# A change to a kernel

A Trainium2 kernel in Tile. Each change is traced through the code before it is run; then its result is given, and at the end why.

## The kernel

This version passes the check below. Parts that the changes do not touch are left out, as marked.

~~~python
from contextlib import ExitStack
import concourse.bass as bass
import concourse.tile as tile
from concourse import mybir
from concourse._compat import with_exitstack
F32 = mybir.dt.float32
AF = mybir.ActivationFunctionType
ALU = mybir.AluOpType
PSUM = bass.MemoryType.PSUM
NL = 4
C = 64
K = 3
EPS = 1e-8
SCALE = 1.0 / float((C * K**2) ** 0.5)
BLUR2 = [x / 32.0 for x in (1.0, 6.0, 15.0, 20.0, 15.0, 6.0, 1.0)]
@with_exitstack
def kernel_body(
    ctx: ExitStack,
    tc: tile.TileContext,
    x: bass.AP,
    x_ends: bass.AP,
    params_s: bass.AP,
# ... lines 23 to 25 left out
):
    nc = tc.nc
    NP, P, NXC = x.shape
    B = 2 * NP
    NQ = B // 4
    HB = B // 2
    NT = 9
    T, Bo = slice(0, C), slice(C, P)
    HALF = (T, Bo)
    nc_v, nc_a, nc_g = nc.vector, nc.scalar, nc.gpsimd
    ctx.enter_context(tc.manual_schedule())
    const = ctx.enter_context(tc.tile_pool(name="const", bufs=1))
    setup = ctx.enter_context(tc.tile_pool(name="setup", bufs=2))
    wd_pool = ctx.enter_context(tc.tile_pool(name="wd_pool", bufs=4))
    s_pool = ctx.enter_context(tc.tile_pool(name="s_pool", bufs=4))
    r_pool = ctx.enter_context(tc.tile_pool(name="r_pool", bufs=2))
    wf_pool = ctx.enter_context(tc.tile_pool(name="wf_pool", bufs=3))
    tpool = ctx.enter_context(tc.tile_pool(name="tpool", bufs=2))
    mpool = ctx.enter_context(tc.tile_pool(name="mpool", bufs=1))
    gpool = ctx.enter_context(tc.tile_pool(name="gpool", bufs=1))
    opool = ctx.enter_context(tc.tile_pool(name="opool", bufs=2))
    ps_conv = ctx.enter_context(tc.tile_pool(name="ps_conv", bufs=2, space=PSUM))
    ps_w = ctx.enter_context(tc.tile_pool(name="ps_w", bufs=1, space=PSUM))
    ps_y = ctx.enter_context(tc.tile_pool(name="ps_y", bufs=1, space=PSUM))
    NM = 2 * C
    N1 = 16
    PS = NM + N1 + 2 * NL
    par_s = const.tile([P, PS + NM + B - N1], F32, name="par_s")
    KC = K * C
    par = const.tile([P, 8 * KC + C], F32, name="par")
# ... lines 56 to 66 left out
    def mwT(l):
        at = C * (l - 2) if l >= 2 else PS + C * l
        return par_s[:, at : at + C]
    def styT(bs):
        at = NM if bs.stop <= N1 else PS + NM - N1
        return par_s[:, at + bs.start : at + bs.stop]
    def weights(at):
        return par[:, at : at + KC].rearrange("i (k o) -> i k o", k=K)
# ... lines 75 to 77 left out
    NX = 2
    PL = NXC // 3
    Xs = [const.tile([P, 2, NXC], F32, name=f"X{i}") for i in range(NX)]
    def load(q, planes=slice(0, 3)):
        if q < NQ:
            at = slice(planes.start * PL, planes.stop * PL)
            for c in range(2):
                nc.sync.dma_start(Xs[q % NX][:, c, at], x[2 * q + c, :, at])
    one = const.tile([P, 1], F32, name="one")
    eps = const.tile([P, 1], F32, name="eps")
    Z = const.tile([P, 384], F32, name="Z")
    E = const.tile([P, NT, C], F32, name="E")
    w1s = const.tile([P, K + 1, K, C], F32, name="w1s")
# ... lines 91 to 96 left out
    Xe = const.tile([P, B, 8], F32, name="Xe")
    def unit(pool, name):
        if pool is ps_w:
            return [pool.tile([P, 512], F32, tag=f"u{r}", name=f"{name}_{r}") for r in range(2)]
        t = pool.tile([P, 2, 512], F32, tag="u", name=name)
        return [t[:, r, :] for r in range(2)]
    NB = 340
    Y = ps_y.tile([P, 2, 512], F32, name="Y")
    def zeros_to_y(sets, n, start=True):
        for i in range(sets):
            rows = HALF[i % 2]
            for cols in HALF:
                nc.tensor.matmul(
                    Y[cols, i % 2, :n],
                    Z[rows, :C],
                    Z[rows, :n],
                    start=start,
                    stop=True,
                    skip_group_check=not start,
                )
    sc, ssq, var, dm, nw = (
        const.tile([P, NL, B], F32, name=n) for n in ("sc", "ssq", "var", "dm", "nw")
    )
    wsq = const.tile([P, NL, K, C], F32, name="wsq")
    q2 = const.tile([P, NL, C], F32, name="q2")
    mbs = const.tile([P, NL], F32, name="mbs")
    def by_layer(ps, bs):
        n = bs.stop - bs.start
        return ps[:, : NL * n].rearrange("c (l b) -> c l b", l=NL)
    def mod_matmul(bs, ps, ls=range(NL)):
        for l in ls:
            for cols in HALF:
                nc.tensor.matmul(
                    by_layer(ps, bs)[cols, l], mwT(l), styT(bs), start=True, stop=True
                )
    def mod_scale(bs, src, ls):
        m = mbs[:, ls, None].to_broadcast([P, ls.stop - ls.start, bs.stop - bs.start])
        nc_v.scalar_tensor_tensor(
            sc[:, ls, bs], by_layer(src, bs)[:, ls], SCALE, m, op0=ALU.mult, op1=ALU.add
        )
    def mod_by_layer(bs, src, dst, f):
        for l in range(NL):
            nc_a.activation(
                dst[:, l, bs], by_layer(src, bs)[:, l], f, bias=mbs[:, l : l + 1], scale=SCALE
            )
    def mod_square(bs, ls=slice(0, NL)):
        nc_v.tensor_mul(ssq[:, ls, bs], sc[:, ls, bs], sc[:, ls, bs])
    def q2_sum(ls):
        nc_v.tensor_add(q2[T, ls], wsq[T, ls, 0, :], wsq[T, ls, 1, :])
        nc_v.tensor_add(q2[T, ls], q2[T, ls], wsq[T, ls, 2, :])
    def var_matmul(bs, ps, ls=range(NL), start=True):
        for l in ls:
            first = start if isinstance(start, bool) else l == start[0]
            for cols in HALF:
                nc.tensor.matmul(
                    by_layer(ps, bs)[cols, l],
                    q2[T, l, :],
                    ssq[T, l, bs],
                    start=first,
                    stop=True,
                    skip_group_check=not first,
                )
    def var_root(bs, src, ls=slice(0, NL), dst=None, eng=nc_a):
        src = by_layer(src, bs)[:, ls]
        dst = dm[:, ls, bs] if dst is None else dst
        nc_a.activation(dst, src, AF.Abs_reciprocal_sqrt, bias=eps)
        if eng is nc_a:
            nc_a.activation(var[:, ls, bs], src, AF.Identity, bias=eps)
        else:
            eng.tensor_scalar(var[:, ls, bs], src, EPS, None, op0=ALU.add)
    d2 = const.tile([P, 16], F32, name="d2")
    n2 = const.tile([P, 16], F32, name="n2")
    def newton(v, y, n):
        nc_v.tensor_mul(n, y, v)
        nc_v.scalar_tensor_tensor(n, n, -0.5, y, op0=ALU.mult, op1=ALU.mult)
        nc_v.scalar_tensor_tensor(y, n, 1.5, y, op0=ALU.add, op1=ALU.mult)
    def first_inverse(bs, src):
        var_root(bs, src, slice(2, 3), d2[:, None], nc_v)
        newton(var[:, 2, bs], d2, n2)
    def var_newton(bs, ls=slice(0, NL)):
        newton(var[:, ls, bs], dm[:, ls, bs], nw[:, ls, bs])
    ALT, ODD, DOWN = slice(0, 4, 2), slice(1, 4, 2), (slice(3, 4), slice(1, 2))
    tA, tB, tC, t0, t0b, t0c, t3, td, tb = (
        const.tile([P, NQ, 2], F32, name=n) for n in ("tA", "tB", "tC", "t0", "t0b", "t0c", "t3", "td", "tb")
# ... lines 181 to 194 left out
    def table_A(bs, d):
        table(nc_v, tA, bs, slice(0, 4, 3), slice(1, 3), sc[:, 3, bs], d)
    def table_B(bs):
        table(nc_g, tB, bs, ALT, DOWN, sc[:, 2, bs], sc[:, 1, bs])
    def table_0(bs):
        table(nc_g, t0, bs, ALT, ODD, sc[:, 0, bs], 1.0)
    def table_0_kinds():
        for t, f in ((t0b, 1.0 / 3.0), (t0c, -2.0)):
            nc_g.tensor_scalar_mul(t, t0, f)
    def table_C(bs, eng=nc_g):
        table(eng, tC, bs, slice(0, 2), slice(2, 4), dm[:, 1, bs], dm[:, 0, bs])
    def table_3(bs):
        table(nc_g, t3, bs, ALT, ODD, dm[:, 3, bs], var[:, 3, bs])
        table(nc_g, td, bs, slice(0, 2), slice(2, 4), dm[:, 3, bs], 1.0)
    def table_b(bs):
        table(nc_g, tb, bs, slice(0, 2), slice(2, 4), oc[:, bs], 1.0)
    def blur_scale(ks):
        for i in ks:
            nc_a.activation(w1s[:, i], w1r, AF.Copy, scale=BLUR2[i])
# ... lines 214 to 236 left out
    def blur_copy(ps, engs):
        for r, (i, j) in enumerate(((0, 5), (5, NT))):
            dst, src = E[:, i:j].rearrange("c e i -> c (e i)"), ps[r][:, : (j - i) * C]
            if engs[r] is nc_a:
                nc_a.copy(dst, src)
            else:
                engs[r].tensor_copy(dst, src)
# ... lines 244 to 246 left out
    def scaled_copy(eng, dst, src, f):
        if eng is nc_a:
            nc_a.activation(dst, src, AF.Copy, scale=f)
        else:
            eng.tensor_scalar(dst, src, f, None, op0=ALU.mult)
    w3x = const.tile([P, 5, C], F32, name="w3x")
    w2n = const.tile([P, 2, C], F32, name="w2n")
    En = const.tile([P, 4, C], F32, name="En")
    def split_weights():
        nc_g.tensor_copy(w3x[:, :K], w3)
        nc_g.tensor_add(w3x[:, K:], w3[:, : K - 1], w3[:, 1:])
        nc_g.tensor_add(w2n, woi[2][:, : K - 1], woi[2][:, 1:])
        nc_g.tensor_scalar_mul(w2n, w2n, -1.0)
    def negated_taps():
        nc_g.tensor_scalar_mul(En, E[:, 1:8:2], -1.0)
    DIRECT = 3
    def scale3(q, engs=(nc_a, nc_a)):
        wd = []
        src = w3 if q < DIRECT else w3x
        n = src.shape[1]
        for j in range(2):
            t = wd_pool.tile([P, 5, C], F32, tag="wd", name=f"wd{q}_{j}")
            scaled_copy(engs[j], t[:, :n], src, tA[:, q, j : j + 1])
            wd.append(t)
        chain[q] = wd
    def tap_matmul(ps, wd, at, n, weight, taps, first=False, last=False):
        for r, rows in enumerate(HALF):
            for c, cols in enumerate(HALF):
                nc.tensor.matmul(
                    ps[r][cols, at * C : (at + n) * C],
                    weight[rows],
                    wd[c if r == 0 else 1 - c][rows, taps],
                    start=first,
                    stop=last,
                    skip_group_check=True,
                )
    def s_tiles(q):
        t = s_pool.tile([P, 2, 8, C], F32, tag="S", name=f"S{q}")
        return [t[:, r] for r in range(2)], t
    def flat(t):
        return t.rearrange("c a o -> c (a o)")
    EVEN = slice(0, K, 2)
    plain = set()
    def stage1(q, pool=None, engs=(nc_a, nc_a), between=None):
        wd = chain[q]
        ps = unit(pool or ps_w, f"psS{q}")
        plain.add(q)
        for k in range(K):
# ... lines 295 to 302 left out
    def stage1_a(q, ps=None):
        ps = ps or unit(ps_w, f"psS{q}")
        wd = chain[q]
        tap_matmul(ps, wd, 3, 2, woi[2][:, 0, :], EVEN, first=True)
        tap_matmul(ps, wd, 4, 2, woi[2][:, 2, :], EVEN)
        tap_matmul(ps, wd, 2, 1, woi[2][:, 1, :], slice(1, 2))
        st, t = s_tiles(q)
        for r in range(2):
            src = ps[r][:, 2 * C : 6 * C].rearrange("c (a o) -> c a o", o=C)
            scaled_copy(nc_a, st[r][:, 0:7:2], src, tB[:, q, r : r + 1])
        chain[q] = wd, ps, st, t
    def stage1_b(q, eng=nc_v):
# ... lines 315 to 317 left out
        for r in range(2):
# ... lines 319 to 324 left out
            )
        if eng is not nc_v:
            eng.tensor_add(t[:, :, 4], t[:, :, 4], t[:, :, 0])
        chain[q] = st
        whole[q] = t
    SHARED = 5, 6
    pshare = const.tile([P, 2, 2, C], F32, name="pshare")
# ... lines 332 to 334 left out
    def tap_differences():
        d = Ed[:, :4].rearrange("c (a b) o -> c a b o", a=2)
        for b in range(2):
            nc_g.tensor_sub(d[:, :, b], E[:, 4 * b : 4 * b + 5 : 4], E[:, 2:7:4])
        nc_g.tensor_sub(Ed[:, 4:], En[:, 1:4:2], En[:, 2:3].to_broadcast([P, 2, C]))
    def share_sums(q):
        t = whole[q]
        nc_v.tensor_add(t[:, :, 1:8:6], t[:, :, 2:4], t[:, :, 4:6])
    def chain_matmul(dst, weight, st, slots, last=False):
        for r, rows in enumerate(HALF):
            for c, cols in enumerate(HALF):
                nc.tensor.matmul(
                    dst[r][cols],
                    weight[rows],
                    st[c if r == 0 else 1 - c][rows, slots, :],
                    start=False,
                    stop=last,
                    skip_group_check=True,
                )
    def share(q, ps):
        p12, p34 = (blocks(ps, slice(i, i + 1)) for i in SHARED)
        chain_matmul(p12, E[:, 2], chain[q], slice(1, 2))
        chain_matmul(p34, E[:, 6], chain[q], slice(1, 2))
        chain_matmul(p34, En[:, 2], chain[q], slice(7, 8))
    def share_out(q, ps):
        for r, src in enumerate(blocks(ps, slice(SHARED[0], SHARED[1] + 1))):
            nc_a.copy(pshare[:, r], src)
    def share_copy(q):
        ps = unit(ps_w, f"psR{q}")
        for r in range(2):
            nc_a.copy(
                ps[r][:, 2 * C : 6 * C].rearrange("c (a b o) -> c a b o", a=2, b=2),
                pshare[:, r, :, None, :].to_broadcast([P, 2, 2, C]),
            )
        shared_ps[q] = ps
# ... lines 370 to 392 left out
    def stage2(q, pool=None, engs=(nc_a, nc_a), between=None):
        st = chain[q]
        shared = q in shared_ps
        ps = stage2_rest(q) if shared else unit(pool or ps_w, f"psR{q}")
        for n, e in enumerate(() if shared else (-2, -1, 0, 1, 2, 3, 4, 5, 6)):
            if e % 2 == 0:
# ... lines 399 to 415 left out
        t = r_pool.tile([P, 2, 10, C], F32, tag="R", name=f"R{q}")
# ... lines 417 to 420 left out
    TAPS = slice(0, 9, 3), slice(1, 9, 3), slice(2, 9, 3)
    def tap(kind, g):
        return K * g + kind
    def new_w(q):
        Wq[q] = (
            wf_pool.tile([P, 9, 2, C], F32, tag="Wf", name=f"Wf{q}"),
            wf_pool.tile([P, 3, K, 2, C], F32, tag="H", name=f"H{q}"),
        )
    def tap_shares():
        nc_g.tensor_sub(Wd[:, 0], woi[0][:, 0, :], woi[0][:, 1, :])
        nc_g.tensor_sub(Wd[:, 1], woi[0][:, 2, :], woi[0][:, 1, :])
    def blocks(ps, at):
        return [b.rearrange("c (a o) -> c a o", o=C)[:, at, :] for b in ps]
    def same_row(dst, weight, t, slots, first=False, last=False):
        for r, rows in enumerate(HALF):
            for c, cols in enumerate(HALF):
                nc.tensor.matmul(
                    dst[r][cols],
                    weight[rows],
                    t[rows, c, slots, :],
                    start=first,
                    stop=last,
                    skip_group_check=True,
                )
    def w_by_group(q, r):
        return Wq[q][0][:, :, r].rearrange("c (g k) o -> c g k o", k=K)
    def stage3_out(q, ps, kinds, engs=(nc_a, nc_a)):
        for r in range(2):
            n = len(kinds)
            src = ps[r][:, : n * K * C].rearrange("c (g k o) -> c g k o", k=n, o=C)
            dst = w_by_group(q, r)[:, :, kinds[0] : kinds[0] + n]
            scaled_copy(engs[r], dst, src, t0[:, q, r : r + 1])
    def r_sums(q, eng):
        t = chain[q]
        for r in (slice(0, 2),) if eng is nc_v else PAIR:
            eng.tensor_add(t[:, r, 7:10], t[:, r, 0:6:2], t[:, r, 1:7:2])
    shared_w = {}
    def stage3_b(q, ps, ahead):
# ... lines 459 to 466 left out
        for i, (at, weight, slots) in enumerate(plan):
            if ahead and i == len(plan) - 1:
                share(ahead, ps)
            same_row(blocks(ps, at), weight, t, slots, i == 0, i == len(plan) - 1)
# ... lines 471 to 494 left out
    def stage3(q, part, pool=None, engs=(nc_a, nc_a)):
        t = chain[q]
        ps = unit(pool or ps_w, f"psW{q}_{part}")
        if part == 0:
            new_w(q)
# ... lines 500 to 519 left out
    def identity(q):
        for r in range(2):
            nc_a.activation(x3[:, r], idn3, AF.Copy, scale=t3[:, q, r : r + 1])
    def residual(q, made):
        W = Wq[q][0]
        if made:
            v = W[:, tap(1, 1)]
            nc_v.tensor_add(v, v, x3)
            return
        for r in range(2):
            v = W[:, tap(1, 1), r, :]
            nc_v.scalar_tensor_tensor(v, idn3, t3[:, q, r : r + 1], v, op0=ALU.mult, op1=ALU.add)
    def sum_of(out, x, f, y, op=ALU.add):
        nc_v.scalar_tensor_tensor(out, x, f, y, op0=ALU.mult, op1=op)
    def taps(q):
        W, H_ = Wq[q]
        merged = (*(W[:, i] for i in TAPS), *(H_[:, i] for i in range(3)))
        return [t.rearrange("c g r o -> c g (r o)") for t in merged]
    def combine_a(q, made=False):
        chain.pop(q)
        a, b, c, h1, h2, h3 = taps(q)
        sum_of(h1, c, -2.0, a)
        residual(q, made)
        sum_of(h3, h1, 1.0 / 6.0, b)
    def combine_b(q, steps=range(3)):
        a, b, c, h1, h2, h3 = taps(q)
        plan = (h2, c, -0.5, a), (h1, b, -3.0, h2, ALU.subtract), (h2, h2, -1.0 / 3.0, b)
        for i in steps:
            sum_of(*plan[i])
    NJ = NB + 2
    Ts = {}
    Gs = {}
    A = {}
    SLOT = {0: ("T04", 0), 4: ("T04", 1), 1: ("T12", 0), 2: ("T12", 1), 3: ("T3", 0)}
    BOTH_PAIRS = slice(0, 2)
    PAIR = slice(0, 1), slice(1, 2)
    def plane(buf, i, pairs=BOTH_PAIRS):
        at = PL * (2 - i) if i < 3 else PL * 2 + 1
        return buf[:, pairs, at : at + NJ]
    def t_tile(q, tag):
        if (q, tag) not in Ts:
            Ts[q, tag] = tpool.tile([P, 2, 1 + (tag != "T3"), PL], F32, tag=tag, name=f"{tag}_{q}")
        return Ts[q, tag]
    def g_tile(q):
        if q not in Gs:
            Gs[q] = gpool.tile([P, 2, 3 * PL], F32, tag="G", name=f"G{q}")
        return Xs[q % NX], Gs[q]
    def in3(q, pairs=BOTH_PAIRS):
        if q < NQ:
            X, t = Xs[q % NX], t_tile(q, "T3")
            nc_v.tensor_sub(t[:, pairs, 0, :NJ], plane(X, 3, pairs), plane(X, 1, pairs))
    def in_g01(q, pairs=BOTH_PAIRS):
        if q < NQ:
            X, g = g_tile(q)
            sum_of(g[:, pairs, PL:], X[:, pairs, : 2 * PL], 0.5, X[:, pairs, PL:], ALU.subtract)
    def in_g2(q, pairs=BOTH_PAIRS):
        if q < NQ:
            X, g = g_tile(q)
            sum_of(plane(g, 2, pairs), plane(X, 3, pairs), 0.5, plane(X, 2, pairs), ALU.subtract)
    def in1(q, eng):
        if q < NQ:
            t, g = t_tile(q, "T12"), Gs[q]
            eng.tensor_add(t[:, :, 0, :NJ], plane(g, 2), plane(g, 1))
    def in2(q, eng):
        if q < NQ:
            t, g = t_tile(q, "T12"), Gs[q]
            eng.tensor_sub(t[:, :, 1, :NJ], plane(g, 2), plane(g, 1))
    def in04(q, pairs=BOTH_PAIRS):
        if q < NQ:
            t, g = t_tile(q, "T04"), Gs[q]
            a, b = g[:, pairs, :NJ], g[:, pairs, 2 * PL : 2 * PL + NJ]
            both = lambda v, step: bass.AP(
                v.tensor, v.offset, [*(list(d) for d in v.ap[:-1]), [step, 2], [1, NJ]]
            )
            nc_v.tensor_sub(t[:, pairs, :, :NJ], both(a, PL), both(b, 1))
    def product(q, m, ps, groups=range(K)):
        W, H_ = Wq[q]
        tag, i = SLOT[m]
        for g in groups:
            for s, rows in enumerate(HALF):
                for c, cols in enumerate(HALF):
# ... lines 601 to 604 left out
                    nc.tensor.matmul(
                        ps[s][cols, :NB],
                        w,
                        Ts[q, tag][rows, c, i, g : g + NB],
                        start=(g == 0 and m == 3),
                        stop=(g == K - 1),
                        skip_group_check=True,
                    )
    def m_tile(tag, q, bufs=1):
        return mpool.tile([P, 2, NB], F32, tag=tag, name=f"{tag}_{q}", bufs=bufs)
    m3c, y1w = {}, {}
    def parts(q):
        if isinstance(A[q], list):
            return [(slice(s, s + 1), A[q][s][:, None, :NB]) for s in range(2)]
        return [(slice(0, 2), A[q][:, :, :NB])]
    def banks(q):
        return A[q] if isinstance(A[q], list) else [A[q][:, s] for s in range(2)]
    Y_banks = [Y[:, s] for s in range(2)]
    def open_a(q):
        A[q] = ps_conv.tile([P, 2, 512], F32, tag="u", name=f"psA{q}")
        return banks(q)
    def conv3(q, pool=None):
        if pool:
            A[q] = unit(pool, f"psA{q}")
        elif q not in A:
            open_a(q)
        product(q, 3, banks(q))
    def copy_m3(q):
        m3c[q] = m_tile("m3", q)
        for s, a in parts(q):
            nc_a.copy(m3c[q][:, s], a)
    def conv1(q, *groups):
        product(q, 1, banks(q), groups or range(K))
    def sum1(q):
        y1w[q] = m_tile("y1", q, 2)
        for s, a in parts(q):
            sum_of(y1w[q][:, s], a, 2.0, m3c[q][:, s])
    def conv2(q, *groups):
        product(q, 2, banks(q), groups or range(K))
    def sum2(q, steps=(0, 1), wide=True):
        if 0 in steps:
            m3 = m3c.pop(q)
            whole = parts(q) if wide else [(s, a[:, :NB]) for s, a in enumerate(banks(q))]
            for s, a in whole:
                sum_of(Y[:, s, :NB], m3[:, s], 3.0, a)
        for s, a in parts(q) if 1 in steps else ():
            nc_v.tensor_sub(y1w[q][:, s], y1w[q][:, s], a)
    def conv4(q, *groups):
        product(q, 4, Y_banks, groups or range(K))
    def conv0(q, *groups):
        product(q, 0, banks(q), groups)
    os = {}
    def output(q, i, s, eng=nc_a):
        if q not in os:
            os[q] = opool.tile([P, 2, K, NB], F32, tag="o", name=f"o{q}")
        d3, add = td[:, q, s : s + 1], tb[:, q, s : s + 1]
        src = (banks(q)[s][:, :NB], y1w[q][:, s], Y[:, s, :NB])[i]
        dst = os[q][:, s, i]
        if eng is nc_a:
            nc_a.activation(dst, src, AF.Identity, bias=add, scale=d3)
        else:
            eng.tensor_scalar(dst, src, d3, add, op0=ALU.mult, op1=ALU.add)
    def store(q, s, planes=slice(0, K), queue=nc.sync):
        queue.dma_start(
            out[q, :, s, planes.start * NB : planes.stop * NB],
            os[q][:, s, planes].rearrange("c i j -> c (i j)"),
        )
    raw = const.tile([P, 512], F32, name="raw")
    WIDE = 6
    ends_ps = {}
    def slot(matmuls, n, ps, wide=WIDE):
        matmuls(ps)
        ends_ps[0] = ps, max(n, wide)
    def last(i, n, j):
        ps, w = ends_ps[0]
        return ps[i][:, : n * w].rearrange("c (b j) -> c b j", b=n)[:, :, :j]
    a1, b1s, c0f, c2f, Da, oc = (
        const.tile([P, B], F32, name=n) for n in ("a1", "b1s", "c0f", "c2f", "Da", "oc")
    )
    wsum = const.tile([P, 3, C], F32, name="wsum")
    cc = [const.tile([P, B], F32, name=f"cc{l}") for l in range(2)]
    def weight_sums(*layers):
        for i in layers:
            w = (woi[1], wio[2], wio[3])[i]
            nc_g.tensor_add(wsum[:, i, :], w[:, 0, :], w[:, 1, :])
            nc_g.tensor_add(wsum[:, i, :], wsum[:, i, :], w[:, 2, :])
    w0s = [woi[0]] + [const.tile([P, K, C], F32, name=f"w0s{i}") for i in range(2)]
    idn3 = const.tile([P, C], F32, name="idn3")
    x3 = const.tile([P, 2, C], F32, name="x3")
    def scaled_weights():
        for t, f in zip(w0s[1:], (1.0 / 3.0, -2.0)):
            nc_g.tensor_scalar_mul(t, woi[0], f)
        nc_g.tensor_scalar_mul(idn3, idn, 1.0 / 3.0)
    def vector_a1(bs):
        nc_g.tensor_mul(a1[:, bs], sc[:, 2, bs], sc[:, 1, bs])
    def vector_Da(bs):
        nc_g.tensor_mul(Da[:, bs], sc[:, 3, bs], dm[:, 2, bs])
    def with_bias(dst, v, l, bs):
        n = bs.stop - bs.start
        nc_g.tensor_mul(dst[:, bs], v[:, bs], bb[:, l : l + 1].to_broadcast([P, n]))
    def vector_c0(bs):
        with_bias(c0f, dm[:, 1], 0, bs)
    def vector_b1(bs):
        with_bias(b1s, sc[:, 2], 1, bs)
    def vector_c2(bs):
        with_bias(c2f, sc[:, 3], 2, bs)
    def const_matmul(l, bs, ps):
        src = c0f if l == 0 else cc[l - 1]
        for cols in HALF:
            nc.tensor.matmul(
                ps[cols, : bs.stop - bs.start], wsum[T, l, :], src[T, bs], start=True, stop=True
            )
    def const_of(l, bs):
        n = bs.stop - bs.start
        at = NB + 4 + l * n
        return Y[:, 0, at : at + n]
    def var_of(bs):
        return Y[:, 0, NB + 4 + 3 * (bs.stop - bs.start) :]
    def const_first(l, bs):
        src = c0f if l == 0 else cc[l - 1]
        for cols in HALF:
            nc.tensor.matmul(
                const_of(l, bs)[cols],
                wsum[T, l, :],
                src[T, bs],
                start=False,
                stop=True,
                skip_group_check=True,
            )
    def const_rest(l, bs, src):
        src = src[:, : bs.stop - bs.start]
        if l == 2:
            nc_v.tensor_mul(oc[:, bs], src, dm[:, 3, bs])
            nc_v.tensor_scalar(oc[:, bs], oc[:, bs], bb[:, 3:4], None, op0=ALU.add)
        else:
            add, f = ((b1s, 2.0), (c2f, 1.0))[l]
            nc_v.tensor_mul(cc[l][:, bs], src, (a1, Da)[l][:, bs])
            nc_v.scalar_tensor_tensor(
                cc[l][:, bs], add[:, bs], f, cc[l][:, bs], op0=ALU.mult, op1=ALU.add
            )
    Xm = const.tile([P, B, 8], F32, name="Xm")
    Xs0 = [Xm[:, :HB], Xm[:, HB:]]
    a0, c0, a2, c2 = (const.tile([P, HB], F32, name=n) for n in ("a0", "c0", "a2", "c2"))
    g1 = const.tile([P, 6, C], F32, name="g1")
    Ye = [const.tile([P, HB, 8], F32, name=f"Ye{s}") for s in range(2)]
    Ue = [const.tile([P, HB, 11], F32, name=f"Ue{s}") for s in range(2)]
    Ve = [const.tile([P, HB, 12], F32, name=f"Ve{s}") for s in range(2)]
    Oe = const.tile([P, B, 3], F32, name="Oe")
    def zeros():
        for t in Ye:
            nc_g.memset(t[:, :, 0:1], 0.0)
            nc_g.memset(t[:, :, 7:8], 0.0)
        for t in Ue:
            nc_g.memset(t[:, :, 0:1], 0.0)
            nc_g.memset(t[:, :, 10:11], 0.0)
        for t in Ve:
            nc_g.memset(t[:, :, 0:2], 0.0)
            nc_g.memset(t[:, :, 10:12], 0.0)
        nc_g.memset(g1, 0.0)
    def spread(t, n):
        return t[:, :, None].to_broadcast([P, t.shape[1], n])
    def blurred(g, src, k1, k3, part):
        for b, f in list(enumerate((k1, k3, k3, k1)))[2 * part : 2 * part + 2]:
            dst = g[:, b : b + K, :]
            nc_v.scalar_tensor_tensor(dst, src, f, dst, op0=ALU.mult, op1=ALU.add)
    def setup_x(h):
        bs = slice(h * HB, (h + 1) * HB)
        nc_v.tensor_tensor(Xm[:, bs], Xe[:, bs], spread(sc[:, 0, bs], 8), op=ALU.mult)
    def setup0():
        for rows, bs in ((T, slice(0, HB)), (Bo, slice(HB, B))):
            nc_v.tensor_mul(a0[rows], dm[rows, 1, bs], dm[rows, 0, bs])
            nc_v.tensor_copy(c0[rows], c0f[rows, bs])
    def setup1(part):
        blurred(g1, woi[1], 0.25, 0.75, part)
    def setup3():
        for rows, bs in ((T, slice(0, HB)), (Bo, slice(HB, B))):
            nc_v.tensor_copy(a2[rows], Da[rows, bs])
            nc_v.tensor_copy(c2[rows], c2f[rows, bs])
# ... lines 783 to 798 left out
    def ends0(ps):
        ends_matmul(
            ps, 6, K, lambda i, r, c: wio[0][:, i, :], lambda i, r, c, m: Xs0[c][:, :, i : i + m]
        )
    def rest0():
        for s in range(2):
            dst = Ye[s][:, :, 1:7]
            nc_v.tensor_tensor(dst, last(s, HB, 6), spread(a0, 6), op=ALU.mult)
    def add0(s):
        dst = Ye[s][:, :, 1:7]
        nc_v.tensor_tensor(dst, dst, spread(c0, 6), op=ALU.add)
    def ends1(part):
        n = 5 - part
        def weight(i, r, c):
            return g1[:, 2 * i + (part if c == 0 else 1 - part), :]
        def moving(i, r, c, m):
            col = 2 - i + (c + part if c else 0)
            return Ye[c][:, :, col : col + m]
        return lambda ps: ends_matmul(ps, n, K, weight, moving)
    def rest1(part):
        n = 5 - part
        for h in range(2):
            bs = slice(h * HB, (h + 1) * HB)
            dst = Ue[h][:, :, 1 + part : 10 : 2]
            nc_v.tensor_tensor(dst, last(h, HB, n), spread(a1[:, bs], n), op=ALU.mult)
    def rest1_bias(h):
        bs = slice(h * HB, (h + 1) * HB)
        dst = Ue[h][:, :, 1:10]
        nc_v.scalar_tensor_tensor(
            dst, spread(b1s[:, bs], 9), 2.0, dst, op0=ALU.mult, op1=ALU.add
        )
    def rest1_edges(h):
        bs = slice(h * HB, (h + 1) * HB)
        for rows, col in ((T, 1), (Bo, 9)):
            dst = Ue[h][rows, :, col]
            nc_v.scalar_tensor_tensor(
                dst, b1s[rows, bs], -0.25, dst, op0=ALU.mult, op1=ALU.add
            )
    def ends2(ps):
        ends_matmul(
            ps,
            8,
            K,
            lambda i, r, c: wio[2][:, i, :],
            lambda i, r, c, m: Ue[c][:, :, i + r : i + r + m],
        )
    def rest2():
        for s in range(2):
            dst = Ve[s][:, :, 2:10]
            nc_v.tensor_tensor(dst, last(s, HB, 8), spread(a2, 8), op=ALU.mult)
    def add2(s):
        dst = Ve[s][:, :, 2:10]
        nc_v.tensor_tensor(dst, dst, spread(c2, 8), op=ALU.add)
    def blur_side(s, part):
        at = (2 * s, 0, 0)[part]
        src = (Ve[s], Ue[s], Ve[s])[part][:, :, at : at + 10 - part]
        dst = (Ue[s], Ve[s], Ue[s])[part][:, :, : 9 - part]
        nc_v.tensor_tensor(dst, src[:, :, :-1], src[:, :, 1:], op=ALU.add)
    def ends3(ps):
        ends_matmul(
            ps,
            3,
            K,
            lambda i, r, c: wio[3][:, i, :],
            lambda i, r, c, m: Ue[c][:, :, i : i + 5 : 2],
            wide=3,
        )
    def rest3():
        for h in range(2):
            bs = slice(h * HB, (h + 1) * HB)
            nc_v.scalar_tensor_tensor(
                Oe[:, bs],
                last(h, HB, 3),
                0.125,
                spread(dm[:, 3, bs], 3),
                op0=ALU.mult,
                op1=ALU.mult,
            )
    def rest3_bias(half):
        rows, xs = ((T, slice(1, 4)), (Bo, slice(4, 7)))[half]
        nc_v.scalar_tensor_tensor(
            Oe[rows], Oe[rows], bb[rows, 3:4], Xe[rows, :, xs], op0=ALU.add, op1=ALU.add
        )
        nc.sync.dma_start(out_ends[rows], Oe[rows].rearrange("c b j -> c (b j)"))
    PART = slice(0, 16), slice(16, 32), slice(32, B)
    pm = [unit(ps_conv, f"psM{i}") for i in range(2)]
    BOTH = nc_a, nc_v
    LATER = slice(PART[0].stop, B)
    n_later = NL * (B - PART[0].stop)
    L2, L01, L3 = slice(2, 3), slice(0, 2), slice(3, 4)
    first = PART[0]
    psB = [Y[:, r] for r in range(2)]
    zeros_to_y(2, 384)
    zeros_to_y(2, 96, False)
    nc_v.tensor_scalar_mul(mbs, mb, SCALE)
    mod_matmul(first, pm[0][0], (2, 3))
    nc_a.activation(wsq[T, 2], wio[2][T], AF.Square)
    blur_scale(range(2))
    mod_matmul(first, pm[1][0], (0, 1))
    zeros_to_y(2, 128, False)
    mod_scale(first, pm[0][0], slice(2, 4))
    mod_square(first, L2)
    q2_sum(L2)
    var_matmul(first, pm[0][1], (2,))
    mod_scale(first, pm[1][0], L01)
    mod_square(first, L01)
    mod_square(first, L3)
    table_B(first)
    table_0(first)
    first_inverse(first, pm[0][1])
    blur_scale(range(2, 4))
    nc_a.activation(wsq[T, 3], wio[3][T], AF.Square)
    blur_matmul(psB, range(5))
    table_A(first, d2)
    scale3(0, BOTH)
    for l in range(2):
        nc_a.activation(wsq[T, l], wio[l][T], AF.Square)
    blur_copy(psB, (nc_a, nc_a))
    q2_sum(L3)
    q2_sum(L01)
    scaled_weights()
    weight_sums(0)
    def rest_of_var():
        var_matmul(first, pm[0][1], (0, 1, 3))
        mod_matmul(LATER, pm[1][1], (0, 1))
    stage1(0, None, BOTH, rest_of_var)
    in_g01(0, PAIR[0])
    scale3(1)
    scale3(2)
    def rest_of_scales():
        var_root(first, pm[0][1], eng=nc_v)
        var_newton(first)
        table_C(first, nc_v)
    stage2(0, None, BOTH, rest_of_scales)
    mod_matmul(LATER, pm[1][1], (2, 3))
    nc_a.copy(raw[:, :n_later], pm[1][1][:, :n_later])
    for of in (vector_c0, vector_a1, vector_b1, table_3, vector_Da, vector_c2):
        of(first)
    weight_sums(1, 2)
    stage1(1, ps_conv)
    in_g01(0, PAIR[1])
    in3(0)
    nc_v.memset(Xs[1][:, :, 0:1], 0.0)
    load(1)
    stage3(0, 0, None, BOTH)
    stage3(0, 1, ps_conv, BOTH)
    const_first(0, first)
    stage1(2)
    combine_a(0)
    const_rest(0, first, const_of(0, first))
    in_g2(0)
    load(NX)
    split_weights()
    in1(0, nc_v)
    combine_b(0)
    in2(0, nc_v)
    stage2(1, ps_conv)
    conv3(0)
    copy_m3(0)
    const_first(1, first)
    const_rest(1, first, const_of(1, first))
    in3(1)
    stage3(1, 0)
    mod_by_layer(LATER, raw, sc, AF.Identity)
    conv1(0)
    const_first(2, first)
    sum1(0)
    in04(0)
    const_rest(2, first, const_of(2, first))
    table_b(first)
    for of in (table_B, vector_a1, table_0, vector_b1, vector_c2):
        of(PART[1])
    negated_taps()
    stage3(1, 1)
    mod_by_layer(LATER, raw, ssq, AF.Square)
    scale3(3)
    conv2(0)
    REST = PART[2]
    SLOTS = {
        10: (ends0, 6, rest0),
        14: (ends1(0), 5, lambda: rest1(0)),
        15: (ends1(1), 4, lambda: rest1(1)),
        19: (ends2, 8, rest2),
    }
    def high(n):
        return Y[:, 1, NB + 4 : NB + 4 + n]
    SMALL = {
        1: (0, PART[1]),
        2: (1, PART[1]),
        3: (2, PART[1]),
        4: (0, REST),
        5: (1, REST),
        6: (2, REST),
    }
    def small(q):
        l, bs = SMALL[q]
        dst = high(bs.stop - bs.start)
        src = c0f if l == 0 else cc[l - 1]
        for cols in HALF:
            nc.tensor.matmul(
                dst[cols], wsum[T, l, :], src[T, bs], start=False, stop=True, skip_group_check=True
            )
    def small_rest(q):
        l, bs = SMALL[q]
        const_rest(l, bs, high(bs.stop - bs.start))
    def layers(i, j):
        return REST, slice(i, j)
    EXTRA = {
        (1, 1): lambda: (small_rest(1), tap_shares()),
        (2, 1): lambda: (small_rest(2), var_root(REST, Y[:, 0])),
        (2, 2): lambda: (table_B(REST), vector_a1(REST)),
        (3, 0): lambda: (var_newton(*layers(2, 3)), var_newton(*layers(0, 2))),
        (3, 1): lambda: (table_A(REST, dm[:, 2, REST]), small_rest(3)),
        (3, 2): lambda: (
            table_b(PART[1]),
            (table_0(REST), table_0_kinds()),
            vector_b1(REST),
            vector_c0(REST),
        ),
    }
    TABLES = {
        4: lambda: (table_C(REST), vector_c2(REST), vector_Da(REST), tap_differences()),
        5: lambda: table_3(REST),
        6: zeros,
    }
    SIDE = {
        4: lambda: var_newton(*layers(3, 4)),
        5: lambda: small_rest(4),
        6: lambda: small_rest(5),
        7: lambda: (small_rest(6), table_b(REST)),
        8: lambda: setup_x(0),
        9: lambda: setup_x(1),
        10: setup0,
        11: lambda: add0(0),
        12: lambda: add0(1),
        13: lambda: setup1(0),
        15: setup3,
        16: lambda: rest1_bias(0),
        17: lambda: rest1_bias(1),
        18: lambda: (rest1_edges(0), rest1_edges(1)),
        20: lambda: add2(0),
        21: lambda: add2(1),
        22: lambda: blur_side(0, 0),
        23: lambda: blur_side(1, 0),
        24: lambda: blur_side(0, 1),
        25: lambda: blur_side(1, 1),
        26: lambda: blur_side(0, 2),
        27: lambda: blur_side(1, 2),
    }
    LATE = {13: lambda: setup1(1)}
    def extra(*at):
        EXTRA.get(at, lambda: None)()
    def side(work, q):
        work.get(q, lambda: None)()
    AHEAD = 3
    FIRST = AHEAD + 1
    def sharing(q):
        return FIRST < q < NQ - 4
    def late(q):
        return AHEAD <= q < NQ - 2
    def outputs(q, i):
        for r in range(2):
            output(q, i, r)
            if late(q):
                store(q, r, slice(i, i + 1))
    def early_turn(q):
        n, c, s = q + 1, q + 2, q + 3 + (q >= AHEAD)
        twice = q == AHEAD
        if q == 1:
            nc.sync.dma_start(Xe, x_ends)
        stage2(c)
        sum2(q, wide=False)
        if q == 0:
            in_g01(n)
        if q == 1:
            in_g2(n)
            load(n + NX)
        combine_a(n)
        combine_b(n)
        if q == 0:
            in_g2(n)
            load(n + NX)
        conv4(q)
        if q == 0:
            var_matmul(PART[1], var_of(PART[1]), start=False)
            var_root(PART[1], var_of(PART[1]))
            var_newton(PART[1])
            table_A(PART[1], dm[:, 2, PART[1]])
            for of in (table_C, vector_c0, table_3, vector_Da):
                of(PART[1])
        if q < 2:
            in1(n, nc_v)
            in2(n, nc_v)
        for i in range(2):
            output(q, 2, i)
        if late(q):
            for i in range(2):
                store(q, i, slice(2, K))
        stage3(c, 0)
        conv3(n)
        copy_m3(n)
        extra(q, 0)
        if q in SMALL:
            l, bs = SMALL[q]
            nc_v.memset(high(bs.stop - bs.start), 0.0)
        in04(n)
        if q:
            in3(c)
        if q > 1:
            in_g01(c)
        stage3(c, 1)
        conv0(q, 0)
        if q in SMALL:
            small(q)
        if q == 2:
            var_matmul(REST, Y[:, 0], start=(0,))
        conv1(n, 0)
        if twice:
            stage1(s - 1)
        else:
            stage1_a(s)
        conv1(n, 1, 2)
        outputs(q, 1)
        if q > 1:
            in_g2(c)
            if not late(q):
                load(c + NX)
        extra(q, 1)
        sum1(n)
        if q == 0:
            in3(c)
        if q == 1:
            in_g01(c)
        conv0(q, 1)
        if twice:
            stage1_a(s)
        else:
            stage1_b(s, nc_g)
        conv0(q, 2)
        for i in range(2):
            output(q, 0, i)
        conv2(n, 0)
        if twice:
            stage1_b(s, nc_g)
        if q == 0:
            in_g01(c)
        if q == 1:
            in_g2(c)
            load(c + NX)
        if q:
            in1(c, nc_g)
            in2(c, nc_g)
        extra(q, 2)
        scale3(s + 1)
        if q == AHEAD - 1:
            scale3(s + 2)
        conv2(n, 1, 2)
        for i in range(2):
            store(q, i, slice(0, 1 if late(q) else K))
    def turn_of(q):
        n, c, s = q + 1, q + 2, q + 4
        entry = q == FIRST
        stage2(c)
        if not entry:
            identity(n)
            if s < NQ:
                scale3(s)
        if entry:
            sum2(q, wide=False)
            conv4(q)
            combine_a(n)
            r_sums(c, nc_v)
        else:
            conv2(q)
            r_sums(c, nc_g)
            sum2(q)
            in2(n, nc_g)
        side(TABLES, q)
        for i in range(3):
            load(c + 1, slice(i, i + 1))
        stage3_b(c, open_a(n), c + 1 if sharing(q) else 0)
        if entry:
            conv0(q, 0, 1)
        else:
            combine_a(n, True)
            conv4(q)
        stage3_a(c)
        combine_b(n)
        conv3(n)
        copy_m3(n)
        if entry:
            outputs(q, 2)
        else:
            conv0(q, 0)
        if s < NQ:
            stage1_a(s)
        if not entry:
            outputs(q, 2)
        in04(n)
        in_g2(c)
        if not entry:
            in_g01(c)
        side(SIDE, q)
        if q in SMALL:
            l, bs = SMALL[q]
            nc_v.memset(high(bs.stop - bs.start), 0.0)
        conv0(q, *((2,) if entry else (1, 2)))
        if entry:
            conv1(n, 0, 1)
            outputs(q, 1)
        if s < NQ:
            stage1_b(s)
        if sharing(q + 1):
            share_sums(s)
        if entry:
            in_g01(c)
        if sharing(q):
            share_copy(c + 1)
        if not entry:
            outputs(q, 1)
        outputs(q, 0)
        if q in SLOTS:
            matmuls, width, rest = SLOTS[q]
            conv1(n, 0, 1)
            slot(matmuls, width, Y_banks)
            rest()
        if s == NQ:
            slot(ends3, 3, unit(ps_w, "psE"), 3)
            rest3()
        if q in SMALL:
            small(q)
        conv1(n, *((2,) if entry or q in SLOTS else range(K)))
        sum1(n)
        in3(c)
        side(LATE, q)
        if s == NQ:
            in04(c)
        in1(c, nc_g)
    for q in range(FIRST):
        early_turn(q)
    for q in range(FIRST, NQ - 3):
        turn_of(q)
    q, n, c = NQ - 3, NQ - 2, NQ - 1
    stage2(c)
    conv2(q)
    in2(n, nc_g)
    stage3(c, 0)
    sum2(q, (0,), False)
    combine_a(n)
    sum2(q, (1,))
    conv4(q)
    combine_b(n)
    conv3(n)
    outputs(q, 2)
    copy_m3(n)
    in_g01(c)
    in_g2(c)
    in3(c)
    stage3(c, 1)
    conv0(q, 0)
    conv1(n)
    outputs(q, 1)
    sum1(n)
    combine_a(c)
    combine_b(c, (0,))
    conv0(q, 1, 2)
    outputs(q, 0)
    conv2(n)
    sum2(n, (0,), False)
    combine_b(c, (1,))
    in1(c, nc_v)
    sum2(n, (1,))
    combine_b(c, (2,))
    in2(c, nc_v)
    q, n = NQ - 2, NQ - 1
    conv3(n)
    copy_m3(n)
    conv4(q, 0, 1)
    for i in range(2):
        output(q, 1, i)
    conv1(n)
    sum1(n)
    conv4(q, 2)
    for i in range(2):
        output(q, 2, i)
        store(q, i, slice(1, K))
    in04(n, PAIR[0])
    in04(n, PAIR[1])
    rest3_bias(0)
    conv0(q, 0)
    conv2(n)
    conv0(q, 1, 2)
    sum2(n, wide=False)
    for i in range(2):
        output(q, 0, i)
        store(q, i, slice(0, 1))
    q = NQ - 1
    for i, queue in enumerate((nc.sync, nc_a)):
        output(q, 1, i, nc_v)
        store(q, i, slice(1, 2), queue)
    rest3_bias(1)
    conv4(q)
    for i, (eng, queue) in enumerate(zip(BOTH, (nc.sync, nc_a))):
        output(q, 2, i, eng)
        store(q, i, slice(2, K), queue)
    conv0(q, *range(K))
    for i, (eng, queue) in enumerate(zip(BOTH, (nc_a, nc.sync))):
        output(q, 0, i, eng)
        store(q, i, slice(0, 1), queue)
def kernel(x, cond_512, L0_cond_weights, L0_cond_biases, L0_cond_mod_w, L0_cond_mod_b):
    import numpy as np
    import concourse.bacc as bacc
    from concourse.bass_utils import run_bass_kernel_spmd
    x, cond, wts, bs, mw, mb = (
        np.asarray(a)
        for a in (x, cond_512, L0_cond_weights, L0_cond_biases, L0_cond_mod_w, L0_cond_mod_b)
    )
    B, _, L = x.shape
    zero = np.zeros_like(x[:, :, :1])
    ends = np.stack(
        [np.concatenate(e, 2) for e in ((zero, x[:, :, :7]), (x[:, :, L - 7 :], zero))]
    )
    NBL = 170
    PL = 2 * NBL + 4
    pad = np.pad(x, ((0, 0), (0, 0), (1, 3 * PL - 1 - L)))
    planes = pad.reshape(B, C, PL, 3).transpose(0, 1, 3, 2)[:, :, ::-1]
    twice = lambda a: np.concatenate([a, a], 0)
    flat = lambda a: a.reshape(C, -1)
    mod = mw.transpose(2, 0, 1)
    by_in, by_out = wts.transpose(0, 2, 3, 1), wts.transpose(0, 1, 3, 2)
    ins = {
        "x": planes.reshape(B // 2, 2 * C, 3 * PL),
        "x_ends": ends.transpose(0, 2, 1, 3).reshape(2 * C, -1, 8),
        "params_s": np.concatenate(
            [
                mod[:, 2],
                mod[:, 3],
                cond.T[:, :16],
                twice(mb.T),
                twice(bs.T),
                mod[:, 0],
                mod[:, 1],
                cond.T[:, 16:],
            ],
            1,
        ),
        "params": np.concatenate(
            [
                flat(w)
                for w in (
                    by_in[2],
                    by_in[1][:, ::-1],
                    np.eye(C, dtype=np.float32),
                    by_in[3],
                    by_out[2],
                    by_in[0],
                    by_in[1],
                    by_out[0],
                    by_out[1],
                )
            ],
            1,
        ),
    }
    nc = bacc.Bacc("TRN2", target_bir_lowering=False, num_devices=1)
    arrays, args = {}, []
    for name, a in ins.items():
        a = np.ascontiguousarray(a)
        arrays[f"in_{name}"] = a
        args.append(
            nc.dram_tensor(f"in_{name}", a.shape, mybir.dt.from_np(a.dtype), kind="ExternalInput").ap()
        )
    for i, shape in enumerate(([B // 4, 2 * C, 2, 6 * NBL], [2 * C, B * 3])):
        args.append(nc.dram_tensor(f"out_{i}", shape, F32, kind="ExternalOutput").ap())
    with tile.TileContext(nc) as tc:
        kernel_body(tc, *args)
    r = run_bass_kernel_spmd(nc, [arrays], core_ids=[0])
    rows, sides = (np.asarray(r.results[0][f"out_{i}"]) for i in range(2))
    rows = rows.reshape(B // 4, 2, C, 2, 3, 2 * NBL)
    rows = rows.transpose(0, 1, 3, 2, 5, 4).reshape(B, C, 6 * NBL)
    sides = sides.reshape(2, C, B, 3).transpose(0, 2, 1, 3)
    return np.concatenate([sides[0], rows[:, :, : L - 6], sides[1]], 2)
~~~

## The check

Each version is built for the chip and then run in the instruction-level simulator with its race detector on. The run must end, and the outputs must be finite and agree with the reference within bounds. A version can fail by a data race, a semaphore race, a deadlock, NaN or inf, wrong values, a read of memory that it has not written, or a refusal by the build. The simulator fills memory that was never written with NaN and refuses most reads of bytes that still belong to an earlier tile. Tile gives a tile its slot at its first write; tiles of one tag take their slots in the order in which the code first writes them, while other ready work may be reordered; a deadlock over slots is found when the kernel is built. The race detector takes semaphore waits and drains, with what follows from them, as order. Queue order serves between TensorE's matmuls and transposes, except in the row-tile case below; on another engine it does not order a compute instruction's write after an earlier compute instruction's read, whatever the distance. It also counts as data races, when nothing orders them, two engines on one PSUM bank and 32-partition quadrant, reads included; two matmuls from different row tiles of one tiling mode into one bank and quadrant; and two Pool instructions in which different Q7 cores both read or both write the same 16 partitions, the cores being counted from each operand's start partition. A wait on an engine's compute instruction covers its earlier compute instructions. Most reads of SBUF or PSUM bytes last written under another tensor's name are refused, padding included.

## Change 1, to the kernel above

~~~diff
--- before.py
+++ after.py
@@ -1052,6 +1052,7 @@
         work.get(q, lambda: None)()
     AHEAD = 3
     FIRST = AHEAD + 1
+    SPREAD = 8
     def sharing(q):
         return FIRST < q < NQ - 4
     def late(q):
@@ -1198,7 +1199,8 @@
         in_g2(c)
         if not entry:
             in_g01(c)
-        side(SIDE, q)
+        if q < SPREAD:
+            side(SIDE, q)
         if q in SMALL:
             l, bs = SMALL[q]
             nc_v.memset(high(bs.stop - bs.start), 0.0)
@@ -1230,6 +1232,8 @@
         conv1(n, *((2,) if entry or q in SLOTS else range(K)))
         sum1(n)
         in3(c)
+        if q >= SPREAD:
+            side(SIDE, q)
         side(LATE, q)
         if s == NQ:
             in04(c)
~~~

### Trace

1. The diff by hunk.
   - Hunk 1 adds `SPREAD = 8`, a Python integer.
   - Hunk 2 puts `side(SIDE, q)` in `turn_of`, after `in_g2(c)` and `in_g01(c)`, under `if q < SPREAD`, so it now runs only for q = 4 to 7.
   - Hunk 3 issues the same call for q >= 8 after `sum1(n)` and `in3(c)` and before `side(LATE, q)`. The tiles moved are those of SIDE entries 8 to 27: Xm, a0, c0, Ye, g1, a2, c2, Ue, Ve. No tile, tag, shape or index changes.

2. Names. `SPREAD` is set in `kernel_body` beside `AHEAD`, before `turn_of` is called. `side` is a plain dictionary lookup. Nothing is left undefined.

3. Trips q = 4 to 7. Here `q < 8` holds, so `var_newton`, `small_rest(4)`, `small_rest(5)` and `small_rest(6)` keep their place before the `nc_v.memset(high(...))` of the same turn. SMALL has keys 1 to 6, so from q = 8 no moved entry reads `high(...)`. That PSUM question closes on `small_rest(6)` sitting at SIDE key 7.

4. What the moved call now passes over. From q = 8 the statements between the old and the new place are `conv0`, `stage1_b`, `share_sums`, `share_copy`, `outputs`, the block `if q in SLOTS:`, the `ends3` block, `conv1(n, ...)`, `sum1(n)` and `in3(c)`. Of these, only the SLOTS and `ends3` blocks name the end-column tiles (Xm, Ye, Ue, Ve, a0, a2). The turns to check are therefore q = 10, 14, 15, 19 and the one with `s == NQ`.

5. Trips 8 and 9. `setup_x(0)` and `setup_x(1)` write the two halves of Xm. The reader is `ends0` through `Xs0`, at q = 10. Both writes still come in earlier turns.

6. Trip 10. SLOTS[10] is `(ends0, 6, rest0)` and SIDE[10] is `setup0`. Does anything in `slot(...)` or `rest()` need what `setup0` writes? `rest0` runs, for s = 0 and 1, `nc_v.tensor_tensor(dst, last(s, HB, 6), spread(a0, 6), op=ALU.mult)`, which reads all of a0, [P, HB]. `setup0` writes a0 with `nc_v.tensor_mul(a0[rows], dm[rows, 1, bs], dm[rows, 0, bs])` for rows T and Bo.
   - Before the change: `setup0`, then `slot`, then `rest0`.
   - After it: `rest0` at the SLOTS block, then `conv1`, `sum1`, `in3`, then `setup0`.

7. Is there an earlier writer of a0 that closes this? a0 comes from `a0, c0, a2, c2 = (const.tile([P, HB], F32, name=n) ...)`, and creating a tile writes nothing. In the printed code its only writer is `setup0`, called only from SIDE[10]; `zeros` clears Ye, Ue, Ve and g1, not a0. The unseen parts likely do not write a0, and the printed `setup0` is visibly the step that prepares a0. Can the dependency tracking restore the order? Dependencies follow the traced order, so the later write becomes a write after a read; the read is not made to wait for a producer traced after it. Both are VectorE instructions, and `tc.manual_schedule()` is entered. So `rest0` reads 128 partitions of HB fp32 values that nothing has written, on every schedule.

8. c0 in that turn. `add0(0)` reads it at q = 11, `add0(1)` at q = 12. `setup0` still comes before both, so c0 holds.

9. Trips 11 to 15. `add0` at 11 and 12 precedes `ends1(0)` at 14, the reader of Ye. `setup1(0)` at 13 still precedes `side(LATE, 13)`, which holds `setup1(1)`, so g1 is complete by 14. At 15, `rest1(1)` uses a1 and Ue, while `setup3` writes a2 and c2, wanted only from 19.

10. Trips 16 to 27. `rest1_bias` and `rest1_edges` at 16 to 18 precede `ends2` at 19, and SIDE has no key 14 or 19. `add2` at 20 and 21 and `blur_side` at 22 to 27 run one per turn in unchanged order. `ends3` belongs to the turn with q + 4 == NQ. B is not printed. If NQ is 32, that turn is 28, after key 27. The body of `ends_matmul` is left out and is not needed here.

11. Weighing. The sole break is turn 10: a0 is read before its only printed writer. It is certain, and the unwritten read itself comes before any NaN could travel through Ye to `Oe`. Race, slot and legality questions raised no competing fault. The forecast is a failure by a read of memory that was never written.

Verdict before the run: it reads memory that it has not written, or goes out of bounds (chance of passing: 3 in 100).

### Result

The version read memory that it had not written, or went out of bounds.

~~~text
RuntimeError: Attempt to read data for sbuf tensor a0_161 (id: 54) accessed memory that's uninitialized
~~~

## Trying a fix

Steps 6 and 7 found it: a0_161 is the tile a0, which rest0 reads in turn 10 before setup0 writes it. The repair must place setup0 ahead of that turn's SLOTS block; joining it to key 9 keeps the late place for every entry.

~~~diff
--- before.py
+++ after.py
@@ -1028,6 +1028,5 @@
         7: lambda: (small_rest(6), table_b(REST)),
         8: lambda: setup_x(0),
-        9: lambda: setup_x(1),
-        10: setup0,
+        9: lambda: (setup_x(1), setup0()),
         11: lambda: add0(0),
         12: lambda: add0(1),
~~~

With setup0 at the end of turn 9, a0 and c0 are written before rest0 and add0. Its inputs are ready: var_newton finishes the needed dm layers by turn 3, and vector_c0, vector_Da and the rest precede it. No tile or byte is added. The other SLOTS turns, 14, 15 and 19, need only entries of earlier keys, and 27 precedes ends3 if NQ is 32. A second hidden fault is unlikely. Chance of passing: 94 in 100.

The patched version passed the check.

The pass confirms that `a0` is written before `rest0` reads it and shows no second fault; the patched version was not run on a chip. The patch cures the fault. It gives up only turn 10 for `setup0`, which now shares the end of turn 9 with `setup_x(1)`; every moved call keeps the late place. An entry for key 9 in `LATE` would have served as well. One input named in the try is wrong: `setup0` reads only `dm` and `c0f`, and `Da`, which `vector_Da` writes, is read by `setup3`.

## Why change 1 failed

The check refuses most reads of SBUF bytes that nothing has written, `rest0`'s read of `a0` among them, and Tile takes dependencies from the traced order, so a writer traced later cannot supply the value. Before the change, `side(SIDE, q)` stood ahead of `if q in SLOTS:` and protected the read. The output on a chip would be at risk too (not run): `rest0` would multiply by whatever those bytes held, and `Ye` carries that on to `Oe`.

The trace in hindsight. Steps 6 and 7 decided it: they place the read before the write within one turn and rule out an earlier printed writer.

Recounted: SLOTS keys 10, 14, 15, 19; SIDE keys in the failing version 4 to 13, 15 to 18, 20 to 27; SMALL keys 1 to 6; `s == NQ` at q = 28 if NQ is 32.

The patched version keeps the late call for all turns from 8, so its pass bears out steps 5, 9 and 10, turn 15 included. It tests step 8 only in part, since `c0` is now written in turn 9. Step 7 took it that no left-out line writes `a0` before `rest0`, which the message bears out; the NQ value was stated as a condition. Step 3 slips on turn 7: 7 is not a SMALL key, so that turn runs no `nc_v.memset(high(...))`; `small_rest(6)` keeps its place there all the same.

To carry over. When a call that dispatches through a per-turn table is moved later in the loop body, check for each key whether the statements passed over in that turn read what its entry writes, or write what it reads or writes. Where the entry is the first writer, such a read meets unwritten memory; where it is not, the read may get an older value.
